# A change to a kernel

A Trainium2 kernel in raw Bass. Each change is traced through the code before it is run; then its result is given, and at the end why.

## The inputs

The reference program's inputs, by name, type and shape:

~~~text
x: float32 [2, 2048, 512]
ctx_1024: float32 [2, 128, 512]
mask_1xSxS2_ff0: float32 [1, 2048, 128]
L0_xattn_kernel_q: float32 [1, 1, 512, 512]
L0_xattn_kernel_k: float32 [1, 1, 512, 512]
L0_xattn_kernel_v: float32 [1, 1, 512, 512]
L0_xattn_bias_q: float32 [512]
L0_xattn_bias_k: float32 [512]
L0_xattn_bias_v: float32 [512]
L0_ffn_weight: float32 [512, 512]
L0_ffn_bias: float32 [512]
L1_xattn_W: float32 [512, 1024]
L1_xattn_b: float32 [512]
L1_ffn_Wg: float32 [512, 16]
L1_ffn_bg: float32 [16]
L1_ffn_w1: float32 [16, 512, 512]
L1_ffn_b1: float32 [16, 1]
L1_ffn_w2: float32 [16, 512, 512]
L1_ffn_b2: float32 [16, 1]
L1_ffn_w3: float32 [16, 512, 512]
L1_ffn_b3: float32 [16, 1]
~~~

## The kernel

This version passes the check below. Parts that the changes do not touch are left out, as marked.

~~~python
from collections import namedtuple
from contextlib import ExitStack
import numpy as np
import concourse.bass as bass
from concourse import mybir
F32 = mybir.dt.float32
F32R = mybir.dt.float32r
FP8 = mybir.dt.float8e4
U32 = mybir.dt.uint32
ALU = mybir.AluOpType
ACT = mybir.ActivationFunctionType
AX_X = mybir.AxisListType.X
P = 128
QBLK = 32
# ... lines 15 to 17 left out
LN_EPS = 1e-5
LOWEST = -3.0e38
def build(nc, io):
    B, S, D = io.x.shape
    KEYS = io.mask_t.shape[0]
    E = io.wg.shape[1]
    TOP = P
    C = D // P
    GRP = 4
    GT = GRP * P
    N = B * S // P
    G = N // GRP
    GB = G // B
    NB = D // QBLK
    SEG = G * E
    ROWS = B * E
    CB = B * KEYS
    assert D == 512 and KEYS == P and SEG == P and C == GRP and S % GT == 0
    ctx = ExitStack()
# ... lines 37 to 43 stand in the diff
        k_top k_cand k_sum k_exp k_tr k_out k_pos a_soft
        a_w d_w g_w p_tok a_thi d_tlo a_h d_hlo p_h p_y d_y
    """.split()
    sm = namedtuple("Semaphores", sem_names)(*[ctx.enter_context(nc.semaphore(n)) for n in sem_names])
# ... lines 48 to 50 left out
    sem_x = [ctx.enter_context(nc.semaphore(f"x_in{i}")) for i in range(XR)]
    sem_mask = [ctx.enter_context(nc.semaphore(f"mask_in{i}")) for i in range(2)]
    sem_seg = [ctx.enter_context(nc.semaphore(f"logits_out{i}")) for i in range(2)]
    sem_bn = [ctx.enter_context(nc.semaphore(f"sums{i}")) for i in range(4)]
    sem_x3 = [ctx.enter_context(nc.semaphore(f"x3_out{i}")) for i in range(2)]
    sem_xn4 = [ctx.enter_context(nc.semaphore(f"xn4_out{i}")) for i in range(2)]
    sem_raw = [ctx.enter_context(nc.semaphore(f"raw_in{i}")) for i in range(RAW)]
    sem_tok = [[ctx.enter_context(nc.semaphore(f"tok_in{i}{b}")) for b in range(B)] for i in range(2)]
    sem_add = [ctx.enter_context(nc.semaphore(f"added{b}")) for b in range(B)]
    top = [-(-nc.sbuf_base // 64) * 64]
    def place(name, shape, dt=F32, at=None):
        size = int(np.prod(shape[1:])) * mybir.dt.size(dt)
        off = top[0] if at is None else at
        if at is None:
            top[0] = off + -(-size // 32) * 32
        return nc.alloc_sbuf_tensor_at(name, shape, dt, offset=off)
    ident = place("ident", [P, P])
# ... lines 68 to 71 left out
    r_all = [place(f"rstd_all{i}", [P, N]) for i in range(2)]
    cgrow = place("logit_shift", [P, B, E])
    eps_exp = place("minus_half", [P, 1])
# ... lines 75 to 77 left out
    at_seg = top[0]
# ... lines 79 to 83 left out
    mv = [place(f"mean_var{i}", [P, slots[i], 2]) for i in range(4)]
    bn6 = [place(f"bn{i}", [P, 2, 6]) for i in range(4)]
    rstd = [place(f"rstd{i}", [P, slots[i], 3]) for i in range(4)]
    amax = place("amax", [P, NB])
    xs = place("xs", [P, NB])
    xrec = place("xrec", [P, NB])
# ... lines 90 to 104 stand in the diff
    x_in = [place(f"x{i}", [P, D]) for i in range(XR)]
    xn1 = place("xn1", [P, D])
    q32 = [place(f"q32_{i}", [P, GT]) for i in range(2)]
    s32 = place("s32", [P, GT])
    s_h, s_l = place("s_h", [P, GT], F32R), place("s_l", [P, GT], F32R)
# ... lines 110 to 114 left out
    at_x2 = top[0]
    x2T = [[place(f"x2T_{i}{n}", [P, C, P], F32R) for n in "hl"] for i in range(2)]
    x2 = [place(f"x2_{i}", [P, D]) for i in range(2)]
    lt = [place(f"lt{i}", [P, GRP, 4 * E]) for i in range(2)]
# ... lines 119 to 122 left out
    at_ab = top[0]
# ... lines 124 to 127 left out
    vbias = place("v_bias", [P, D])
    at_cd = top[0]
    x3 = [place(f"x3_{i}", [P, D]) for i in range(2)]
    xn4 = [place(f"xn4_{i}", [P, D]) for i in range(2)]
    top[0] = at_cd + 16 * 1024
    assert top[0] <= nc.sbuf_usable_end, (top[0], nc.sbuf_usable_end)
# ... lines 134 to 148 stand in the diff
    exps = place("exps", [P, GT])
    pos = place("pos", [P, TOP], U32)
    pack = place("pack", [P, 2 * TOP + 1])
# ... lines 152 to 167 left out
    h_h = [place(f"hT_h{i}", [P, C, B * P], F32R) for i in range(2)]
    h_l = [place(f"hT_l{i}", [P, C, B * P], F32R) for i in range(2)]
    y = [[place(f"y{i}{b}", [P, D]) for b in range(B)] for i in range(2)]
# ... lines 171 to 180 stand in the diff
    def rows_on_all(v, n):
        return v.rearrange("(a n) -> a n", a=1).to_broadcast([P, n])
    def link(eng, ins, sem, chain):
        chain[0] += 1
        ins.then_inc(sem, 1)
        eng.wait_ge(sem, chain[0])
    def three_passes(pe, out, pairs):
        last = None
        n = 0
        for a_h, a_l, b_h, b_l in pairs:
            for a, b in ((a_h, b_h), (a_h, b_l), (a_l, b_h)):
                last = pe.matmul(out, a, b, start=(n == 0), stop=(n == 3 * len(pairs) - 1))
                n += 1
        return last
    def four_transposes(pe, bank, src):
        for c in range(C):
            last = pe.transpose(bank[:, c * P:(c + 1) * P], src[:, c * P:(c + 1) * P], ident[:, :])
# ... lines 198 to 200 left out
    def spread(s, n):
        return s.unsqueeze(2).to_broadcast([P, n, QBLK])
# ... lines 203 to 208 left out
    LAST = N + 3
    def valid(j):
        return 0 <= j < N
    def q_of(n):
# ... lines 213 to 219 stand in the diff
        return g if (k + 1) % GRP == 0 and 0 <= g < G else None
    def parts_of(k):
        g = (k - 6) // GRP
        return g if (k - 6) % GRP == 0 and 0 <= g < G else None
    def logits_of(k):
        return parts_of(k - 1)
    def counts(order):
# ... lines 227 to 235 stand in the diff
        order += [(e, 0), (e - 1, 2), (e, 1)]
    order += [(E - 1, 2)]
    when = {w: i for i, w in enumerate(order)}
    AHEAD = 3
    def lo_done(eng, i):
        if i < AHEAD:
            eng.wait_ge(sm.g_w, i + 1)
        else:
# ... lines 244 to 250 stand in the diff
        eng.wait_ge(sm.a_seg, G)
        for s in range(2):
            eng.wait_ge(sem_x3[s], 16 * (N // 2))
            eng.wait_ge(sem_xn4[s], 16 * (N // 2))
            eng.wait_ge(sem_seg[s], 16 * (G // 2))
    def bank1(j):
        return ps_ta if j in (1, 3) else ps_tb
    def used(eng, i):
        e, layer = order[i]
        if layer == 2:
            eng.wait_ge(sm.p_y, B * (e + 1))
        else:
            eng.wait_ge(sm.p_h, 4 * e + 2 * layer + 2)
# ... lines 264 to 344 left out
    def _(pe):
# ... lines 346 to 348 left out
        def t1(j):
# ... lines 350 to 358 left out
            four_transposes(pe, bank1(j), xn1).then_inc(sm.p_t1, 1)
        def t2(j):
            pe.wait_ge(sm.g_xd, j + 1)
            pe.wait_ge(sm.d_lo1, min(j + 10, N))
            if j >= 1:
                pe.wait_ge(sm.d_lo2, j)
            four_transposes(pe, ps_tb, xd).then_inc(sm.p_t2, 1)
        def t3(j):
            pe.wait_ge(sm.d_x2, j + 1)
# ... lines 368 to 394 stand in the diff
            if g == 0:
                pe.wait_ge(sm.g_set, GS["k23"])
# ... lines 397 to 402 stand in the diff
        def attend(j):
            g, b = j // GRP, batch(j)
            pe.wait_ge(sm.s_lo, g + 1)
            pe.wait_ge(sm.d_x1, j)
            if j == 0:
                pe.wait_ge(sm.a_set, A["k3"])
                pe.wait_ge(sm.d_set, V["v0"])
            if j == N // B:
                pe.wait_ge(sm.d_set, V["v1"])
            three_passes(pe, ps_av[:, :], [(s_h[:, cols(j)], s_l[:, cols(j)], v_h[:, b, :], v_l[:, b, :])])\
                .then_inc(sm.p_av, 1)
        def ffn(j):
            pe.wait_ge(sm.d_lo2, j + 1)
            pe.wait_ge(sm.d_x2, j)
            if j == 0:
                pe.wait_ge(sm.d_set, V["wf3"])
            three_passes(pe, ps_f[:, :], [(xd_h[:, d, :], xd_l[:, d, :], wf_h[:, d, :], wf_l[:, d, :])
                                          for d in range(C)]).then_inc(sm.p_f, 1)
        def mix(j):
            pe.wait_ge(sm.d_lo3, j + 1)
            pe.wait_ge(sm.d_x3, j)
            pe.wait_ge(sm.a_l, j)
            pe.wait_ge(sm.a_s, min(1 + (j + 3) // GRP, G))
            if j == 0:
# ... lines 427 to 445 stand in the diff
            pe.wait_ge(sm.d_lo3, min(GRP * g + 6, N))
            pe.transpose(ps_ta[0:E * GRP, 0:P], lg_t[:, :], ident[:, :]).then_inc(sm.p_seg, 1)
        def keys():
            pe.wait_ge(sm.c_ctx, 16)
            pe.wait_ge(sm.c_wk, 16)
            for c in range(C):
                e = slice(c * P, (c + 1) * P)
                out = (ps_av, ps_f)[c // 2][:, (c % 2) * CB:(c % 2 + 1) * CB]
                for d in range(C):
                    last = pe.matmul(out, stage[1][:, d, e], ctx_raw[:, d, :], start=(d == 0), stop=(d == C - 1))
                last.then_inc(sm.p_set, 1)
        def values(b):
            pe.wait_ge(sm.c_wv, 16)
# ... lines 459 to 468 stand in the diff
            for oc in range(C):
                last = pe.transpose(bank[:, oc * P:(oc + 1) * P], w[:, oc, kc * P:(kc + 1) * P], ident[:, :])
            last.then_inc(sm.p_set, 1)
        def ffn_weights():
            pe.wait_ge(sm.g_set, GS["wf"])
            pe.wait_ge(sm.a_set, A["k3"])
            for kc in range(C):
                if kc == 1:
                    pe.wait_ge(sm.d_set, V["va0"])
                if kc == 3:
                    pe.wait_ge(sm.a_s, 1)
# ... lines 480 to 488 stand in the diff
            pe.wait_ge(sm.g_set, GS["mean"])
# ... lines 490 to 511 stand in the diff
        def mean_row(b):
            pe.wait_ge(sm.d_set, V["cbcol"])
            if b == 1:
                pe.wait_ge(sm.d_lo3, 1)
            for o in range(C):
                last = pe.transpose((ps_c, ps_ta)[b][:, o * P:(o + 1) * P], on_all(o, b), ident[:, :])
            last.then_inc(sm.p_set, 1)
        def gate_shift():
            for b in range(B):
                for o in range(C):
                    last = pe.matmul(ps_s[:, b * E:(b + 1) * E], on_all(o, b), wgf[:, o, 0:E],
                                     start=(o == 0), stop=(o == C - 1))
            last.then_inc(sm.p_set, 1)
# ... lines 525 to 537 left out
        q_chunk(*q_of(1))
        t1(5)
        q_chunk(*q_of(2))
        t1(6)
# ... lines 542 to 557 stand in the diff
            if valid(k - 1):
                ffn(k - 1)
# ... lines 560 to 567 stand in the diff
                q_chunk(*q_units(k)[0])
            elif valid(k - 2):
                pe.wait_ge(sm.a_q, N)
                keep_warm(3 if valid(k) else 6, wq_h, ps_q[0])
            if k == 2:
                mean_row(0)
                gate_shift()
            if valid(k):
                t2(k)
# ... lines 577 to 586 stand in the diff
                logit_rows(logits_of(k))
            if valid(k - 2):
                mix(k - 2)
        phase1_over(pe)
        pe.wait_ge(sm.k_sum, 1)
        pe.transpose(ps[1][:, 0:ROWS], top_i[:, :], ident[0:ROWS, 0:ROWS]).then_inc(sm.k_tr, 1)
        pe.wait_ge(sm.k_out, 1)
        pe.transpose(ps[0][:, 0:ROWS], top_v[:, :], ident[0:ROWS, 0:ROWS]).then_inc(sm.k_tr, 1)
# ... lines 595 to 606 left out
        def hidden(e, layer):
            i = when[(e, layer)]
            wh, wl = weights(i)
            if layer == 0:
                pe.wait_ge(sm.d_tlo, B * (e + 1))
                xh, xl = tok_h, tok_l
            else:
                pe.wait_ge(sm.d_hlo, 4 * e + 2)
                xh, xl = h_h[0], h_l[0]
            for pair in range(2):
# ... lines 617 to 619 left out
                for o in range(2):
                    c = 2 * pair + o
                    f = slice(c * P, (c + 1) * P)
                    last = three_passes(pe, ps_hid[n % 4][:, o * B * P:(o + 1) * B * P],
# ... lines 624 to 654 left out
    def _(act):
        def norm(which, j, src, dst, sem, g_sem):
# ... lines 657 to 659 left out
            scale = r_all[1][:, j:j + 1] if which == 3 else r[:, n, 1:2]
            act.activation(dst[:, :], src[:, :], ACT.Identity, bias=r[:, n, 2:3], scale=scale)\
                .then_inc(sem, 1)
        def hi(sem, dst, src):
            act.activation(dst, src, ACT.Copy).then_inc(sem, 1)
        def setup(what):
            if what in ("wq0", "wq1"):
                half = slice(0, 2) if what == "wq0" else slice(2, 4)
                act.wait_ge(sm.c_wq0 if what == "wq0" else sm.c_wq1, 16)
                hi(sm.a_set, wq_h[:, half, :], stage[0][:, half, :])
            if what in ("k0", "k1", "k2", "k3"):
                act.wait_ge(sm.c_misc, CONSTS)
                c = int(what[1])
                act.wait_ge(sm.p_set, T["k1" if c < 2 else "k3"])
                src = (ps_av, ps_f)[c // 2][:, (c % 2) * CB:(c % 2 + 1) * CB]
                act.activation(k32[:, c, :], src, ACT.Relu, bias=bk[:, c:c + 1])
                act.activation(k_h[:, c, :], src, ACT.Relu, bias=bk[:, c:c + 1]).then_inc(sm.a_set, 1)
            if what in ("v0", "v1"):
                b = int(what[1])
                act.wait_ge(sm.d_set, V["va0" if b == 0 else "va1"])
                act.activation(v_h[:, b, :], v32[:, b, :], ACT.Relu).then_inc(sm.a_set, 1)
            if what in ("wf0", "wf1", "wf2", "wf3"):
                act.wait_ge(sm.p_set, T[what])
                kc = int(what[2])
                hi(sm.a_set, wf_h[:, kc, :], ps_wf[kc][:, :])
# ... lines 685 to 691 stand in the diff
                hi(sm.a_set, cbias[:, b, :], (ps_c, ps_ta)[b][:, :])
        def norm1(j):
            act.wait_ge(sm.p_t1, j)
            norm(0, j, x_in[j % XR], xn1, sm.a_xn1, sm.g_r1)
        def hi1(j):
            act.wait_ge(sm.p_t1, j + 1)
            act.wait_ge(sm.p_q, max(0, GRP * (j // GRP - 1)))
            hi(sm.a_hi1, xT1[j // GRP % 2][0][:, :, cols(j)], in4(bank1(j)))
        def q_relu(g, c, n):
            if n == 0:
                act.wait_ge(sm.c_misc, CONSTS)
            act.wait_ge(sm.p_q, n + 1)
            if n >= 2:
                act.wait_ge(sm.g_qlo, n - 1)
            act.activation(q32[n % 2][:, :], ps_q[n % 2][:, :], ACT.Relu, bias=bq[:, c:c + 1])
            act.wait_ge(sm.p_s, g)
            act.activation(q_h[:, c, :], ps_q[n % 2][:, :], ACT.Relu, bias=bq[:, c:c + 1]).then_inc(sm.a_q, 1)
        def s_relu(g):
            act.wait_ge(sm.p_s, g + 1)
            act.wait_ge(sm.s_lo, g)
            act.activation(s32[:, :], ps_s[:, :], ACT.Relu, scale=float(D) ** -0.5).then_inc(sm.a_s, 1)
# ... lines 713 to 734 left out
        norm1(6)
        q_relu(*q_of(2))
        hi1(6)
# ... lines 738 to 748 stand in the diff
        setup("wf3")
        hi1(9)
# ... lines 751 to 771 stand in the diff
                hi1(j)
# ... lines 773 to 779 stand in the diff
                    act.wait_ge(sem_xn4[j % 2], 16 * (j // 2))
                norm(3, j, x3[j % 2], xn4[j % 2], sm.a_xn4, sm.g_r4)
# ... lines 782 to 787 stand in the diff
                setup("row0")
            j = k
            if valid(j):
                act.wait_ge(sm.p_t2, j + 1)
                act.wait_ge(sm.p_f, j)
                hi(sm.a_hi2, xd_h[:, :, :], in4(ps_tb))
            if k == 0:
                setup("v1")
            j = k + 10
# ... lines 797 to 805 stand in the diff
            if g is not None:
                act.wait_ge(sm.p_seg, g + 1)
                if g == 0:
# ... lines 809 to 833 left out
        def relu(e, layer, pair):
# ... lines 835 to 838 left out
            bias = (b1, b2)[layer][:, e:e + 1]
# ... lines 840 to 864 left out
    def _(dve):
        chain = [0]
        def then(ins):
            link(dve, ins, sm.d_chain, chain)
# ... lines 869 to 872 left out
        def mean_var(which, j, sem):
            dve.wait_ge(sem_bn[which], bn_count[which])
            dve.bn_aggr(mv[which][:, j % slots[which], :], bn6[which][:, j % 2, :]).then_inc(sem, 1)
# ... lines 876 to 878 left out
        def lo(sem, dst, src, hi_part):
            dve.tensor_tensor(dst, src, hi_part, ALU.subtract).then_inc(sem, 1)
        def quantise_scales(am, r75, sc, rec):
            then(dve.tensor_scalar(sc, am, r75, SCALE_FLOOR, ALU.mult, ALU.max))
            then(dve.reciprocal(rec, sc))
        def setup(what):
            if what == "wgc":
                dve.wait_ge(sm.p_set, T["wgm"])
# ... lines 887 to 911 stand in the diff
                dve.tensor_copy(cgrow[:, :, :], ps_s[:, 0:B * E].rearrange("p (b e) -> p b e", b=B))\
                    .then_inc(sm.d_set, 1)
            if what in ("wq0", "wq1"):
                half = slice(0, 2) if what == "wq0" else slice(2, 4)
                dve.wait_ge(sm.a_set, A[what])
                lo(sm.d_set, wq_l[:, half, :], stage[0][:, half, :], wq_h[:, half, :])
            if what in ("va0", "va1"):
# ... lines 919 to 925 stand in the diff
                dve.scalar_tensor_tensor(v_l[:, b, :], v32[:, b, :], 0.0, v_h[:, b, :], ALU.max, ALU.subtract)\
                    .then_inc(sm.d_set, 1)
            w = stage[3][:, :, :].rearrange("p c (n k) -> p (c n) k", k=QBLK)
            am, sc, rec = (t[:, :] for t in wstat)
            if what == "wf scales":
                dve.wait_ge(sm.c_wf, 16)
                then(dve.tensor_reduce(am, w, AX_X, ALU.max, apply_absolute_value=True))
                quantise_scales(am, 1.0 / FP6_MAX, sc, rec)
# ... lines 934 to 942 stand in the diff
                lo(sm.d_set, wf_l[:, kc, :], ps_wf[kc][:, :], wf_h[:, kc, :])
            if what == "mean":
                dve.wait_ge(sm.c_ctx, 16)
                dve.tensor_reduce(csum[:, :], ctx_raw[:, :, :].rearrange("p c (b t) -> p (c b) t", b=B),
                                  AX_X, ALU.add).then_inc(sm.d_set, 1)
        def stats1(j):
            dve.wait_ge(sem_x[j % XR], 16 * (j // XR + 1))
            stats(0, j, x_in[j % XR], sm.d_st1)
        def lo1(j):
            i = j // GRP % 2
            dve.wait_ge(sm.a_hi1, j + 1)
            lo(sm.d_lo1, xT1[i][1][:, :, cols(j)], in4(bank1(j)), xT1[i][0][:, :, cols(j)])
        def s_mask(g):
            dve.wait_ge(sm.a_s, g + 1)
            dve.wait_ge(sem_mask[g % 2], 16 * (g // 2 + 1))
            dve.tensor_tensor(s32[:, :], s32[:, :], mask[g % 2][:, :], ALU.add).then_inc(sm.d_s, 1)
            dve.wait_ge(sm.d_s, g + 1)
            dve.wait_ge(sm.p_av, GRP * g)
# ... lines 961 to 970 left out
        lo1(2)
        lo1(3)
        setup("wgc")
        setup("wq0")
# ... lines 975 to 1000 stand in the diff
            four = slice(GRP * g, GRP * (g + 1))
            both = lt[g % 2]
            then(dve.tensor_tensor(lg_sum[:, :, :], both[:, :, 0:2 * E], both[:, :, 2 * E:4 * E], ALU.add))
            then(dve.tensor_tensor(lg[:, :, :], lg_sum[:, :, E:2 * E],
# ... lines 1005 to 1008 left out
        def logit_scale(g):
            dve.wait_ge(sm.g_r4, GRP * (g + 1))
            dve.wait_ge(sm.p_seg, g)
            four = slice(GRP * g, GRP * (g + 1))
            dve.tensor_tensor(lg_t[:, :].rearrange("p (e a) -> p a e", a=GRP), lg[:, :, :],
                              r_all[1][:, four].unsqueeze(2).to_broadcast([P, GRP, E]), ALU.mult).then_inc(sm.d_lg, 1)
        for k in range(LAST + 1):
            j = k
            if valid(j):
                dve.wait_ge(sm.p_av, j + 1)
# ... lines 1019 to 1025 left out
            if valid(j):
                dve.wait_ge(sm.p_c, j + 1)
                dve.wait_ge(sm.g_x2b, j + 1)
                dve.wait_ge(sm.g_r3, j + 1)
# ... lines 1030 to 1037 stand in the diff
                sums(3, j, x3[j % 2])
# ... lines 1039 to 1045 stand in the diff
                dve.wait_ge(sm.a_xc, k + 1)
                dve.tensor_reduce(amax[:, :], blocks(xc[:, :]), AX_X, ALU.max, apply_absolute_value=True)\
                    .then_inc(sm.d_amax, 1)
            if valid(j):
                mean_var(3, j, sm.d_st4)
            if valid(k):
# ... lines 1052 to 1058 left out
                dve.wait_ge(sm.d_xs, k + 1)
                then(dve.reciprocal(xrec[:, :], xs[:, :]))
                then(dve.tensor_scalar(xrq[:, :], xrec[:, :], r[:, 1:2], -1.0 / FP6_TO_FP8, ALU.mult, ALU.mult))
# ... lines 1062 to 1070 stand in the diff
            if valid(j):
                dve.wait_ge(sm.a_hi3, j + 1)
                lo(sm.d_lo3, x2T[j % 2][1][:, :, :], in4(ps_ta), x2T[j % 2][0][:, :, :])
            j = k + 9
            if valid(j) and k >= 1:
                lo1(j)
# ... lines 1077 to 1083 stand in the diff
                dve.wait_ge(sm.g_x1b, j + 1)
                dve.tensor_tensor(x2[j % 2][:, :], ps_f[:, :], x1[j % 2][:, :], ALU.add).then_inc(sm.d_x2, 1)
                dve.wait_ge(sm.d_x2, j + 1)
                stats(2, j, x2[j % 2], sm.d_st3)
# ... lines 1088 to 1099 left out
            if k == 2:
                setup("cg")
            if valid(k):
# ... lines 1103 to 1108 stand in the diff
        for r in range(TOP // 8):
            now = seg if r == 0 else left[r % 3]
            eight = pack[:, 8 * r:8 * r + 8]
# ... lines 1112 to 1116 left out
            if r == 0:
                dve.tensor_scalar(negm[:, :], pack[:, 0:1], -1.0, None, ALU.mult).then_inc(sm.k_exp, 1)
# ... lines 1119 to 1122 left out
            last = now
        dve.tensor_scalar(pack[:, TOP:2 * TOP], pos[:, :], segbase[:, 0:1], None, ALU.add).then_inc(sm.k_top, 1)
# ... lines 1125 to 1141 left out
        while reach:
            def half(t, h, s=reach):
                return t[:, :].rearrange("p (n h s) -> p n h s", h=2, s=s)[:, :, h, :]
            def part(t, s=reach):
# ... lines 1146 to 1202 left out
        def hidden_lo(e, layer, pair):
# ... lines 1204 to 1206 left out
            part = slice(2 * pair, 2 * pair + 2)
# ... lines 1208 to 1235 left out
    def _(pool):
        chain = [0]
        def then(ins):
            link(pool, ins, sm.g_chain, chain)
        def rstd_of(which, j, d_sem, sem):
# ... lines 1241 to 1248 left out
            if which == 1:
                pool.tensor_scalar(r[:, 2:3], r[:, 1:2], 1.0 / FP6_MAX, None, ALU.mult).then_inc(sem, 1)
            else:
                pool.tensor_scalar(r[:, 2:3], m[:, 0:1], inverse, -1.0, ALU.mult, ALU.mult).then_inc(sem, 1)
        def lo(sem, dst, src, hi_part):
            pool.tensor_tensor(dst, src, hi_part, ALU.subtract).then_inc(sem, 1)
        pool.memset(eps_exp[:, :], -0.5).then_inc(sm.g_set, 1)
        pool.memset(mean_w[:, :], 1.0 / D).then_inc(sm.g_set, 1)
        pool.wait_ge(sm.g_set, GS["half"])
        def q_lo(g, c, n):
            pool.wait_ge(sm.a_q, n + 1)
            lo(sm.g_qlo, q_l[:, c, :], q32[n % 2][:, :], q_h[:, c, :])
        def s_lo(g):
            pool.wait_ge(sm.d_shi, g + 1)
# ... lines 1263 to 1285 stand in the diff
        pool.tensor_tensor(w, wf8[:, :].rearrange("p (n k) -> p n k", k=QBLK), spread(wstat[1][:, :], C * NB),
                           ALU.mult).then_inc(sm.g_set, 1)
        def mix_bias(j):
            pool.wait_ge(sm.p_t3, j + 1)
            pool.wait_ge(sm.d_st3, j + 1)
            if j == 0:
                pool.wait_ge(sm.a_set, A["row0"])
            if j == N // B:
                pool.wait_ge(sm.a_set, A["row1"])
            pool.tensor_tensor(x2[j % 2][:, :], x2[j % 2][:, :], cbias[:, batch(j), :], ALU.add).then_inc(sm.g_x2b, 1)
        for k in range(LAST + 1):
# ... lines 1297 to 1302 left out
            if valid(k):
# ... lines 1304 to 1306 left out
                pool.wait_ge(sm.p_t2, k)
                pool.tensor_tensor(blocks(xd[:, :]), blocks(q8[:, :]), spread(xs64[:, :], NB), ALU.mult)\
                    .then_inc(sm.g_xd, 1)
            if valid(k):
# ... lines 1311 to 1313 left out
                pool.tensor_tensor(x1[k % 2][:, :], x1[k % 2][:, :], fbias[:, :], ALU.add).then_inc(sm.g_x1b, 1)
            if valid(k - 1):
                rstd_of(2, k - 1, sm.d_st3, sm.g_r3)
            g = scores_of(k)
            if g is not None:
# ... lines 1319 to 1328 stand in the diff
        def gather(e):
            if e >= 2:
                pool.wait_ge(sm.p_tok, B * (e - 1))
# ... lines 1332 to 1337 left out
        def add(e):
# ... lines 1339 to 1389 left out
def kernel(**inputs):
# ... lines 1391 to 1400 left out
    for name, a in arrays.items():
        io[name] = nc.dram_tensor(name, a.shape, mybir.dt.from_np(a.dtype), kind="ExternalInput").ap()
    shape = arrays["x"].shape
    io["w"] = [io["w1"], io["w2"], io["w3"]]
    io["out"] = nc.dram_tensor("out", shape, F32, kind="ExternalOutput").ap()
    io["xn4"] = nc.dram_tensor("xn4", (shape[0] * shape[1], shape[2]), F32, kind="Internal").ap()
# ... lines 1407 to 1409 left out
~~~

## The check

Each version is built for the chip and then run in the instruction-level simulator with its race detector on. The run must end, and the outputs must be finite and agree with the reference within bounds. A version can fail by a data race, a semaphore race, a deadlock, NaN or inf, wrong values, a read of memory that it has not written, or a refusal by the build. The simulator fills memory that was never written with NaN and refuses most reads of bytes that still belong to an earlier tile.

## Change 1, to the kernel above

~~~diff
--- before.py
+++ after.py
@@ -37,7 +37,7 @@
     sem_names = """
         c_ident c_misc c_wg c_ctx c_vbias c_late c_wq0 c_wq1 c_wk c_wv c_wf c_wc1 c_wc2
         a_set d_set g_set p_set d_chain g_chain
-        p_av p_t1 p_t2 p_t3 p_q p_f p_c p_s p_l p_seg
+        p_av p_t1 p_t2 p_t3 p_q p_f p_c p_s p_seg
         d_x1 d_st1 d_st2 d_st3 d_st4 d_lo1 d_lo2 d_lo3 d_lg d_x2 d_x3 d_xs d_q8 d_amax d_s d_shi
         a_xn1 a_xc a_xn4 a_hi1 a_hi2 a_hi3 a_q a_s a_l a_seg
         g_r1 g_r2 g_r3 g_r4 g_x1b g_xd g_qlo g_x2b s_lo
@@ -90,15 +90,17 @@
     xrq = place("xrq", [P, NB])
     xs64 = place("xs64", [P, NB])
     wgf = place("wg_pair", [P, C, 2 * E])
-    wgs = place("wg_split", [P, C, 4 * E], F32R)
     ids = place("ids", [P, ROWS], U32)
     vals = place("vals", [P, ROWS])
     phase_base = top[0]
     wq_h, wq_l = place("wq_h", [P, C, D], F32R), place("wq_l", [P, C, D], F32R)
     at_wf = top[0]
     wf_h, wf_l = place("wf_h", [P, C, D], F32R), place("wf_l", [P, C, D], F32R)
-    at_wc = top[0]
-    wc_h, wc_l = place("wc_h", [P, C, D], F32R), place("wc_l", [P, C, D], F32R)
+    HALF = D // 2
+    WIDE = HALF + 2 * E
+    wc_h = place("wc_wg_h", [P, C, 2, WIDE], F32R)
+    at_wcl = top[0]
+    wc_l = place("wc_l", [P, C, D], F32R)
     k_h, k_l = place("kT_h", [P, C, CB], F32R), place("kT_l", [P, C, CB], F32R)
     v_h, v_l = place("v_h", [P, B, D], F32R), place("v_l", [P, B, D], F32R)
     mask = [place(f"mask{i}", [P, GT]) for i in range(2)]
@@ -134,15 +136,17 @@
     KB = 1024
     stage = [place(f"stage{i}", [P, C, D], at=at)
              for i, at in enumerate((at_cd, at_cd + 8 * KB, at_x2 + 8 * KB, at_x2))]
-    ctx_raw = place("ctx_raw", [P, C, CB], at=at_wc + 8 * KB)
-    v32 = place("v32", [P, B, D], at=at_wc + 12 * KB)
+    ctx_raw = place("ctx_raw", [P, C, CB], at=at_wcl)
+    v32 = place("v32", [P, B, D], at=at_wcl + 4 * KB)
     k32 = place("k32", [P, C, CB], at=at_ab + 4 * KB)
     wf8 = place("ffn_w_fp8", [P, C * D], FP8, at=at_ab)
     wstat = [place(f"ffn_w_stat{i}", [P, C * NB], at=at_seg + 256 * i) for i in range(3)]
+    junk = place("mix_w_scaled", [P, C, D], at=at_ab + 4 * KB)
+    crow = place("mix_mean_rows", [B, D], at=at_x2 + 12 * KB)
     csum = place("ctx_sum", [P, C * B], at=at_seg + KB)
     cbcol = place("mix_bias_col", [P, C * B], at=at_seg + KB + 64)
     bccol = place("mix_b_col", [P, C], at=at_seg + KB + 128)
-    w1mean = place("mix_w_mean", [P, C], at=at_seg + KB + 160)
+    w1mean = place("mix_w_minus_mean", [P, C], at=at_seg + KB + 160)
     mean_w = place("mean_w", [P, P], at=at_seg + KB + 512)
     top[0] = phase_base
     left = [place(f"left{i}", [P, GT]) for i in range(3)]
@@ -171,10 +175,13 @@
     assert top[0] <= nc.sbuf_usable_end, (top[0], nc.sbuf_usable_end)
     def banks(*names):
         return [ctx.enter_context(nc.psum_tensor(n, [P, GT], F32)) for n in names]
-    ps = banks(*[f"bank{i}" for i in range(8)])
+    ps = banks(*[f"bank{i}" for i in range(6)])
+    ps_cs = ctx.enter_context(nc.psum_tensor("banks67", [P, 2 * GT], F32))
+    ps += [ps_cs[:, 0:GT], ps_cs[:, GT:2 * GT]]
+    both_halves = ps_cs[:, :].rearrange("p (a n) -> p a n", a=2)
     ps_ta, ps_tb, ps_q, ps_av, ps_f, ps_c, ps_s = ps[0], ps[1], ps[2:4], ps[4], ps[5], ps[6], ps[7]
     ps_wf = (ps_f, ps_c, ps_ta, ps_s)
-    ps_wc = (ps_c, ps_s, ps_ta, ps_c)
+    ps_wc = (ps_c, ps_s, ps_c, ps_s)
     ps_tok, ps_hid, ps_y = ps[0:2], ps[2:6], ps[6:8]
     def chunked(w):
         return w.rearrange("(c p) n -> p c n", p=P)
@@ -213,7 +220,7 @@
         return n // GRP, n % GRP, n
     def q_units(k):
         if k < 3:
-            return {1: [q_of(4), q_of(5)], 2: [q_of(7)]}.get(k, [])
+            return {1: [q_of(5), q_of(6)], 2: [q_of(7)]}.get(k, [])
         return [q_of(k + GRP + 1)] if k + GRP + 1 < N else []
     def scores_of(k):
         g = (k + 1) // GRP
@@ -227,9 +234,9 @@
         at = {what: n + 1 for n, what in enumerate(order.split())}
         at["all"] = len(order.split())
         return at
-    A = counts("wq0 wq1 k0 k1 k2 k3 v0 wf0 wf1 wf2 wf3 v1 wc0 wc1 wc2 wc3 row0 row1")
-    V = counts("wgc wq0 wq1 mean wf8 wcn va0 v0 wf0 wf1 wf2 wf3 va1 wc0 wc1 wc2 v1 w1g wc3 cbcol cg")
-    T = counts("wgm k0 k1 k2 k3 v0 wf0 wf1 wf2 wf3 v1 w1g wc0 wc1 wc2 wc3 col row0 cg row1")
+    A = counts("wq0 wq1 k0 k1 k2 k3 wsum v0 wf0 wf1 wf2 wf3 wcn v1 wc0 wc1 wc2 wc3 crow row0 row1")
+    V = counts("wgc wq0 wq1 wf8 va0 v0 wf0 wf1 wf2 wf3 va1 mean wc0 wc1 v1 w1g wc2 wc3 cbcol cg")
+    T = counts("wgm k0 k1 k2 k3 v0 wf0 wf1 wf2 wf3 v1 wc0 wc1 w1g wc2 wc3 crow col row0 cg row1")
     GS = counts("half mean k01 k23 wf")
     order = [(0, 0), (0, 1)]
     for e in range(1, E):
@@ -244,7 +251,6 @@
             eng.wait_ge(sm.d_w, i - AHEAD + 1)
     def phase1_over(eng):
         eng.wait_ge(sm.p_c, N)
-        eng.wait_ge(sm.p_l, N)
         eng.wait_ge(sm.p_seg, G)
         eng.wait_ge(sm.d_x3, N)
         eng.wait_ge(sm.a_l, N)
@@ -368,27 +374,34 @@
             if j >= 1:
                 pe.wait_ge(sm.d_lo3, j)
             else:
-                pe.wait_ge(sm.d_set, V["wc2"])
+                pe.wait_ge(sm.d_set, V["w1g"])
             if j == 1:
                 pe.wait_ge(sm.a_set, A["row1"])
             if j >= 6:
                 pe.wait_ge(sm.a_seg, (j - 6) // GRP + 1)
             four_transposes(pe, ps_ta, x2[j % 2]).then_inc(sm.p_t3, 1)
-        def q_chunk(g, c, n):
+        def q_chunk(g, c, n, half=None):
             if n == 0:
                 pe.wait_ge(sm.a_set, A["wq1"])
                 pe.wait_ge(sm.d_set, V["wq1"])
             pe.wait_ge(sm.d_lo1, GRP * (g + 1))
             if n >= 2:
                 pe.wait_ge(sm.a_q, n - 1)
-            if n == 4:
+            if n == 5:
                 pe.wait_ge(sm.d_set, V["va1"])
-            if n == 5:
-                pe.wait_ge(sm.d_set, V["w1g"])
             xh, xl = xT1[g % 2]
             e = slice(c * P, (c + 1) * P)
-            three_passes(pe, ps_q[n % 2][:, :], [(wq_h[:, d, e], wq_l[:, d, e], xh[:, d, :], xl[:, d, :])
-                                                 for d in range(C)]).then_inc(sm.p_q, 1)
+            parts = [(wq_h[:, d, e], wq_l[:, d, e], xh[:, d, :], xl[:, d, :]) for d in range(C)]
+            if half is None:
+                three_passes(pe, ps_q[n % 2][:, :], parts).then_inc(sm.p_q, 1)
+            else:
+                for d in (2 * half, 2 * half + 1):
+                    w_hi, w_lo, x_hi, x_lo = parts[d]
+                    pe.matmul(ps_q[n % 2][:, :], w_hi, x_hi, start=(d == 0), stop=False)
+                    pe.matmul(ps_q[n % 2][:, :], w_hi, x_lo, start=False, stop=False)
+                    last = pe.matmul(ps_q[n % 2][:, :], w_lo, x_hi, start=False, stop=(d == C - 1))
+                if half == 1:
+                    last.then_inc(sm.p_q, 1)
         def scores(g):
             b = g // GB
             pe.wait_ge(sm.g_qlo, GRP * (g + 1))
@@ -397,6 +410,7 @@
             if g >= 1:
                 pe.wait_ge(sm.a_s, g)
                 pe.wait_ge(sm.a_l, GRP * g - 3)
+                pe.wait_ge(sm.d_x3, GRP * g - 3)
             keys = slice(b * KEYS, (b + 1) * KEYS)
             three_passes(pe, ps_s[:, :], [(k_h[:, c, keys], k_l[:, c, keys], q_h[:, c, :], q_l[:, c, :])
                                           for c in range(C)]).then_inc(sm.p_s, 1)
@@ -427,19 +441,25 @@
                 pe.wait_ge(sm.d_set, V["cg"])
                 pe.wait_ge(sm.a_set, A["row0"])
             xh, xl = x2T[j % 2]
-            def low(d):
-                last = pe.matmul(ps_c[:, :], xl[:, d, :], wc_h[:, d, :], start=False, stop=False)
-                pe.matmul(ps_s[:, 0:2 * E], xl[:, d, :], wgs[:, d, 0:2 * E], start=False, stop=False)
+            def high(d):
+                for a in range(2):
+                    last = pe.matmul(both_halves[:, a, 0:WIDE], xh[:, d, :], wc_h[:, d, a, :],
+                                     start=(d == 0), stop=(d == C - 1))
                 return last
-            for d in range(C):
-                if d >= 1:
-                    low(d)
-                pe.matmul(ps_c[:, :], xh[:, d, :], wc_h[:, d, :], start=(d == 0), stop=False)
-                both = pe.matmul(ps_s[:, 0:4 * E], xh[:, d, :], wgs[:, d, :], start=(d == 0), stop=(d == C - 1))
-                last = pe.matmul(ps_c[:, :], xh[:, d, :], wc_l[:, d, :], start=False, stop=(d == C - 1))
-                if d == 0:
-                    low(d)
-            both.then_inc(sm.p_l, 1)
+            def low_weights(d):
+                for a in range(2):
+                    pe.matmul(both_halves[:, a, 0:HALF], xh[:, d, :], wc_l[:, d, a * HALF:(a + 1) * HALF],
+                              start=False, stop=False)
+            def low_tokens(d):
+                pe.matmul(both_halves[:, 0, 0:WIDE], xl[:, d, :], wc_h[:, d, 0, :], start=False, stop=False)
+                pe.matmul(both_halves[:, 1, 0:HALF], xl[:, d, :], wc_h[:, d, 1, 0:HALF], start=False, stop=False)
+            high(0)
+            low_weights(0)
+            low_tokens(0)
+            for d in range(1, C):
+                low_tokens(d)
+                low_weights(d)
+                last = high(d)
             last.then_inc(sm.p_c, 1)
         def logit_rows(g):
             pe.wait_ge(sm.d_lg, g + 1)
@@ -459,10 +479,10 @@
             if b == 0:
                 pe.wait_ge(sm.d_set, V["wgc"])
             else:
-                pe.wait_ge(sm.a_q, 3)
+                pe.wait_ge(sm.a_q, 4)
             keys = slice(b * KEYS, (b + 1) * KEYS)
             for d in range(C):
-                last = pe.matmul((ps_c, ps_q[0])[b][:, :], ctx_raw[:, d, keys], stage[2][:, d, :],
+                last = pe.matmul((ps_c, ps_q[1])[b][:, :], ctx_raw[:, d, keys], stage[2][:, d, :],
                                  start=(d == 0), stop=(d == C - 1))
             last.then_inc(sm.p_set, 1)
         def turned(bank, w, kc):
@@ -480,9 +500,10 @@
                 turned(ps_wf[kc], stage[3], kc)
         def mix_weights(kc):
             if kc == 0:
+                pe.wait_ge(sm.a_set, A["wcn"])
                 pe.wait_ge(sm.d_set, V["wf3"])
-            if kc == 3:
-                pe.wait_ge(sm.d_set, V["wc0"])
+            if kc == 2:
+                pe.wait_ge(sm.d_set, V["wc1"])
             turned(ps_wc[kc], stage[0], kc)
         def gate_means():
             pe.wait_ge(sm.c_wg, 16)
@@ -490,22 +511,23 @@
             for d in range(C):
                 last = pe.matmul(ps_c[:, 0:E], mean_w[:, :], wgf[:, d, 0:E], start=(d == 0), stop=(d == C - 1))
             last.then_inc(sm.p_set, 1)
-        def mix_gate(chunks):
-            pe.wait_ge(sm.d_set, V["wcn"])
-            pe.wait_ge(sm.a_q, 4)
-            for c in chunks:
+        def mix_gate():
+            for c in range(C):
                 for o in range(C):
-                    last = pe.matmul(ps_q[1][:, c * E:(c + 1) * E], stage[0][:, o, c * P:(c + 1) * P],
+                    last = pe.matmul(ps_ta[:, c * E:(c + 1) * E], stage[0][:, o, c * P:(c + 1) * P],
                                      wgf[:, o, 0:E], start=(o == 0), stop=(o == C - 1))
-            if chunks[-1] == C - 1:
-                last.then_inc(sm.p_set, 1)
+            last.then_inc(sm.p_set, 1)
+        def mean_rows():
+            pe.wait_ge(sm.c_wc2, 16)
+            pe.wait_ge(sm.d_set, V["wc3"])
+            for d in range(C):
+                last = pe.matmul(ps_s[0:B, :], csum[:, d * B:(d + 1) * B], stage[1][:, d, :],
+                                 start=(d == 0), stop=(d == C - 1))
+            last.then_inc(sm.p_set, 1)
         def mean_columns():
-            pe.wait_ge(sm.c_wc2, 16)
-            pe.wait_ge(sm.d_set, V["wc1"])
+            pe.wait_ge(sm.a_set, A["crow"])
             for o in range(C):
-                for d in range(C):
-                    last = pe.matmul(ps_s[:, o * B:(o + 1) * B], stage[1][:, d, o * P:(o + 1) * P],
-                                     csum[:, d * B:(d + 1) * B], start=(d == 0), stop=(d == C - 1))
+                last = pe.transpose(ps_s[:, o * B:(o + 1) * B], crow[:, o * P:(o + 1) * P], ident[0:B, 0:B])
             last.then_inc(sm.p_set, 1)
         def on_all(o, b):
             return cbcol[:, o * B + b:o * B + b + 1].to_broadcast([P, P])
@@ -542,16 +564,16 @@
         q_chunk(*q_of(3))
         t1(7)
         values(0)
+        scores(0)
         t1(8)
-        scores(0)
         ffn_weights()
         attend(0)
         t1(9)
         values(1)
         attend(1)
-        mix_gate((0, 1))
+        q_chunk(*q_of(4), half=0)
         t2(0)
-        mix_gate((2, 3))
+        q_chunk(*q_of(4), half=1)
         for k in range(1, LAST + 1):
             if valid(k - 2):
                 t3(k - 2)
@@ -560,8 +582,11 @@
             if valid(k + 9):
                 t1(k + 9)
             if k == 1:
-                for kc in range(3):
-                    mix_weights(kc)
+                mix_weights(0)
+                mix_weights(1)
+                mix_gate()
+            if k == 2:
+                mean_columns()
             if scores_of(k) is not None:
                 scores(scores_of(k))
             if q_units(k):
@@ -577,10 +602,10 @@
             if valid(k + 1):
                 attend(k + 1)
             if k == 1:
+                mix_weights(2)
+                mix_weights(3)
                 q_chunk(*q_units(k)[1])
-                mix_weights(3)
-                q_chunk(*q_of(6))
-                mean_columns()
+                mean_rows()
             if k == 2:
                 mean_row(1)
             if logits_of(k) is not None:
@@ -685,7 +710,23 @@
             if what in ("wc0", "wc1", "wc2", "wc3"):
                 act.wait_ge(sm.p_set, T[what])
                 kc = int(what[2])
-                hi(sm.a_set, wc_h[:, kc, :], ps_wc[kc][:, :])
+                hi(sm.a_set, wc_h[:, kc, :, 0:HALF], ps_wc[kc][:, :].rearrange("p (a n) -> p a n", a=2))
+            if what == "wsum":
+                act.wait_ge(sm.c_wc1, 16)
+                act.wait_ge(sm.g_set, GS["k23"])
+                for c in range(C):
+                    last = act.activation(junk[:, c, :], stage[0][:, c, :], ACT.Copy, scale=-1.0 / D,
+                                          accum_out=w1mean[:, c:c + 1])
+                last.then_inc(sm.a_set, 1)
+            if what == "wcn":
+                act.wait_ge(sm.a_set, A["wsum"])
+                for c in range(C):
+                    last = act.activation(stage[0][:, c, :], stage[0][:, c, :], ACT.Identity, bias=w1mean[:, c:c + 1],
+                                          scale=1.0)
+                last.then_inc(sm.a_set, 1)
+            if what == "crow":
+                act.wait_ge(sm.p_set, T["crow"])
+                act.activation(crow[:, :], ps_s[0:B, :], ACT.Copy, scale=1.0 / KEYS).then_inc(sm.a_set, 1)
             if what in ("row0", "row1"):
                 act.wait_ge(sm.p_set, T[what])
                 b = int(what[3])
@@ -738,11 +779,12 @@
         norm1(7)
         q_relu(*q_of(3))
         hi1(7)
+        setup("wsum")
         norm1(8)
         setup("v0")
+        s_relu(0)
         hi1(8)
         norm1(9)
-        s_relu(0)
         setup("wf0")
         setup("wf1")
         setup("wf2")
@@ -751,21 +793,23 @@
         for k in range(LAST + 1):
             j = k - 3
             if valid(j):
-                act.wait_ge(sm.p_l, j + 1)
+                act.wait_ge(sm.p_c, j + 1)
                 if j // GRP >= 2:
                     act.wait_ge(sm.d_lg, j // GRP - 1)
-                act.activation(lt[j // GRP % 2][:, j % GRP, :], ps_s[:, 0:4 * E], ACT.Copy).then_inc(sm.a_l, 1)
+                four = lt[j // GRP % 2][:, j % GRP, :].rearrange("p (a n) -> p a n", a=2)
+                act.activation(four, both_halves[:, :, HALF:WIDE], ACT.Copy).then_inc(sm.a_l, 1)
             j = k
             if valid(j):
                 act.wait_ge(sm.d_st2, j + 1)
                 act.wait_ge(sm.d_q8, j)
                 act.activation(xc[:, :], x1[j % 2][:, :], ACT.Identity, bias=mv[1][:, j % 4, 0:1], scale=-1.0)\
                     .then_inc(sm.a_xc, 1)
+            if k == 0:
+                setup("wcn")
             j = k - 2
             if valid(j):
                 act.wait_ge(sm.p_t3, j + 1)
                 act.wait_ge(sm.p_c, max(0, j - 1))
-                act.wait_ge(sm.p_l, max(0, j - 1))
                 hi(sm.a_hi3, x2T[j % 2][0][:, :, :], in4(ps_ta))
             j = k + 9
             if valid(j) and k >= 1:
@@ -773,7 +817,6 @@
             if k == 1:
                 setup("wc0")
                 setup("wc1")
-                setup("wc2")
             j = k - 3
             if valid(j):
                 if j >= 2:
@@ -782,6 +825,8 @@
             g = scores_of(k)
             if g is not None:
                 s_relu(g)
+            if k == 1:
+                q_relu(*q_of(4))
             if q_units(k):
                 q_relu(*q_units(k)[0])
             if k == 2:
@@ -797,9 +842,10 @@
             if valid(j):
                 norm1(j)
             if k == 1:
+                setup("wc2")
+                setup("wc3")
                 q_relu(*q_units(k)[1])
-                setup("wc3")
-                q_relu(*q_of(6))
+                setup("crow")
             if k == 2:
                 setup("row1")
             g = logits_of(k)
@@ -887,25 +933,20 @@
                 lo(sm.d_set, wgf[:, :, 0:E], wgf[:, :, 0:E], ps_c[:, 0:E].unsqueeze(1).to_broadcast([P, C, E]))
             if what == "w1g":
                 dve.wait_ge(sm.p_set, T["w1g"])
-                then(dve.tensor_copy(wgf[:, :, E:2 * E], ps_q[1][:, 0:C * E].rearrange("p (c e) -> p c e", c=C)))
-                then(dve.tensor_copy(wgs[:, :, 0:2 * E], wgf[:, :, :]))
-                lo(sm.d_set, wgs[:, :, 2 * E:4 * E], wgf[:, :, :], wgs[:, :, 0:2 * E])
-            if what == "wsum":
-                dve.wait_ge(sm.c_wc1, 16)
-                then(dve.tensor_reduce(w1mean[:, :], stage[0][:, :, :], AX_X, ALU.add))
-                then(dve.tensor_scalar(w1mean[:, :], w1mean[:, :], 1.0 / D, None, ALU.mult))
-            if what == "wcn":
-                lo(sm.d_set, stage[0][:, :, :], stage[0][:, :, :], w1mean[:, :].unsqueeze(2).to_broadcast([P, C, D]))
+                then(dve.tensor_copy(wgf[:, :, E:2 * E], ps_ta[:, 0:C * E].rearrange("p (c e) -> p c e", c=C)))
+                then(dve.tensor_copy(wc_h[:, :, 0, HALF:WIDE], wgf[:, :, :]))
+                lo(sm.d_set, wc_h[:, :, 1, HALF:WIDE], wgf[:, :, :], wc_h[:, :, 0, HALF:WIDE])
             if what in ("wc0", "wc1", "wc2", "wc3"):
                 kc = int(what[2])
                 dve.wait_ge(sm.a_set, A[what])
-                lo(sm.d_set, wc_l[:, kc, :], ps_wc[kc][:, :], wc_h[:, kc, :])
+                halves = lambda t: t.rearrange("p (a n) -> p a n", a=2)
+                lo(sm.d_set, halves(wc_l[:, kc, :]), halves(ps_wc[kc][:, :]), wc_h[:, kc, :, 0:HALF])
             if what == "cbcol":
                 dve.wait_ge(sm.c_late, LATE)
                 dve.wait_ge(sm.p_set, T["col"])
-                dve.scalar_tensor_tensor(cbcol[:, :].rearrange("p (c b) -> p c b", b=B),
-                                         ps_s[:, 0:C * B].rearrange("p (c b) -> p c b", b=B), 1.0 / KEYS,
-                                         bccol[:, :].unsqueeze(2).to_broadcast([P, C, B]), ALU.mult, ALU.add)\
+                dve.tensor_tensor(cbcol[:, :].rearrange("p (c b) -> p c b", b=B),
+                                  ps_s[:, 0:C * B].rearrange("p (c b) -> p c b", b=B),
+                                  bccol[:, :].unsqueeze(2).to_broadcast([P, C, B]), ALU.add)\
                     .then_inc(sm.d_set, 1)
             if what == "cg":
                 dve.wait_ge(sm.p_set, T["cg"])
@@ -919,7 +960,7 @@
                 b = int(what[2])
                 dve.wait_ge(sm.c_vbias, 16)
                 dve.wait_ge(sm.p_set, T["v0" if b == 0 else "v1"])
-                dve.tensor_tensor(v32[:, b, :], (ps_c, ps_q[0])[b][:, :], vbias[:, :], ALU.add).then_inc(sm.d_set, 1)
+                dve.tensor_tensor(v32[:, b, :], (ps_c, ps_q[1])[b][:, :], vbias[:, :], ALU.add).then_inc(sm.d_set, 1)
             if what in ("v0", "v1"):
                 b = int(what[1])
                 dve.wait_ge(sm.a_set, A[what])
@@ -934,9 +975,11 @@
                 then(dve.tensor_scalar(rec, rec, 1.0 / FP6_TO_FP8, None, ALU.mult))
                 then(dve.tensor_scalar(sc, sc, FP6_TO_FP8, None, ALU.mult))
             if what == "wf8":
-                dve.tensor_tensor(wf8[:, :].rearrange("p (n k) -> p n k", k=QBLK), w, spread(rec, C * NB),
-                                  ALU.mult, saturate=False)\
-                    .then_inc(sm.d_set, 1)
+                for c in range(C):
+                    part = slice(c * NB, (c + 1) * NB)
+                    last = dve.tensor_tensor(wf8[:, c * D:(c + 1) * D].rearrange("p (n k) -> p n k", k=QBLK),
+                                             w[:, part, :], spread(rec[:, part], NB), ALU.mult, saturate=False)
+                last.then_inc(sm.d_set, 1)
             if what in ("wf0", "wf1", "wf2", "wf3"):
                 kc = int(what[2])
                 dve.wait_ge(sm.a_set, A[what])
@@ -975,26 +1018,22 @@
         setup("wq1")
         stats1(4)
         stats1(5)
-        setup("mean")
         setup("wf scales")
         lo1(4)
         stats1(6)
+        stats1(7)
+        lo1(5)
+        stats1(8)
+        stats1(9)
+        lo1(6)
         setup("wf8")
-        lo1(5)
-        stats1(7)
-        setup("wsum")
-        lo1(6)
-        stats1(8)
-        setup("wcn")
         lo1(7)
-        stats1(9)
         setup("va0")
         setup("v0")
-        lo1(8)
         s_mask(0)
         s_lo_first()
         setup("wf0")
-        setup("wf1")
+        lo1(8)
         def logit_parts(g):
             dve.wait_ge(sm.a_l, GRP * (g + 1))
             dve.wait_ge(sm.g_r3, GRP * (g + 1))
@@ -1030,8 +1069,9 @@
                 if j >= 2:
                     dve.wait_ge(sem_x3[j % 2], 16 * (j // 2))
                     dve.wait_ge(sm.a_xn4, j - 1)
-                dve.scalar_tensor_tensor(x3[j % 2][:, :], ps_c[:, :], r_all[0][:, j:j + 1], x2[j % 2][:, :],
-                                         ALU.mult, ALU.add).then_inc(sm.d_x3, 1)
+                halves = lambda t: t[:, :].rearrange("p (a n) -> p a n", a=2)
+                dve.scalar_tensor_tensor(halves(x3[j % 2]), both_halves[:, :, 0:HALF], r_all[0][:, j:j + 1],
+                                         halves(x2[j % 2]), ALU.mult, ALU.add).then_inc(sm.d_x3, 1)
             j = k - 3
             if valid(j):
                 dve.wait_ge(sm.d_x3, j + 1)
@@ -1039,7 +1079,7 @@
             if logits_of(k) is not None:
                 logit_scale(logits_of(k))
             if k == 0:
-                lo1(9)
+                setup("wf1")
             if k == 1:
                 stats1(10)
             if valid(k):
@@ -1062,9 +1102,11 @@
                 dve.tensor_tensor(blocks(q8[:, :]), blocks(xc[:, :]), spread(xrq[:, :], NB), ALU.mult, saturate=False)\
                     .then_inc(sm.d_q8, 1)
             if k == 0:
+                lo1(9)
                 setup("wf2")
                 setup("wf3")
                 setup("va1")
+                setup("mean")
             if k == 2:
                 setup("cbcol")
             j = k - 2
@@ -1077,7 +1119,6 @@
             if k == 1:
                 setup("wc0")
                 setup("wc1")
-                setup("wc2")
             j = k - 1
             if valid(j):
                 dve.wait_ge(sm.p_f, j + 1)
@@ -1103,6 +1144,7 @@
                 dve.wait_ge(sm.a_hi2, k + 1)
                 lo(sm.d_lo2, xd_l[:, :, :], in4(ps_tb), xd_h[:, :, :])
             if k == 1:
+                setup("wc2")
                 setup("wc3")
         phase1_over(dve)
         last = seg
@@ -1263,23 +1305,27 @@
             lo(sm.s_lo, s_l[:, :], s32[:, :], s_h[:, :])
         def rstd1(j):
             rstd_of(0, j, sm.d_st1, sm.g_r1)
+        def rstd1_pair(j):
+            r, m = rstd[0][:, j:j + 2, :], mv[0][:, j:j + 2, :]
+            pool.wait_ge(sm.d_st1, j + 2)
+            then(pool.tensor_scalar(r[:, :, 0], m[:, :, 1], LN_EPS, None, ALU.add))
+            then(pool.tensor_tensor(r[:, :, 1], r[:, :, 0], eps_exp[:, :].to_broadcast([P, 2]), ALU.pow))
+            then(pool.tensor_tensor(r[:, :, 2], m[:, :, 0], r[:, :, 1], ALU.mult))
+            pool.tensor_scalar(r[:, :, 2], r[:, :, 2], -1.0, None, ALU.mult).then_inc(sm.g_r1, 2)
         rstd1(0)
         rstd1(1)
         rstd1(2)
         rstd1(3)
-        rstd1(4)
-        rstd1(5)
+        rstd1_pair(4)
         for h in range(2):
             half = slice(2 * h, 2 * h + 2)
             pool.wait_ge(sm.a_set, A["k1" if h == 0 else "k3"])
             lo(sm.g_set, k_l[:, half, :], k32[:, half, :], k_h[:, half, :])
-        rstd1(6)
         q_lo(*q_of(0))
-        rstd1(7)
+        rstd1_pair(6)
         q_lo(*q_of(1))
-        rstd1(8)
+        rstd1_pair(8)
         q_lo(*q_of(2))
-        rstd1(9)
         q_lo(*q_of(3))
         pool.wait_ge(sm.d_set, V["wf8"])
         w = stage[3][:, :, :].rearrange("p c (n k) -> p (c n) k", k=QBLK)
@@ -1319,10 +1365,10 @@
                 s_lo(g)
             if valid(k + 10):
                 rstd1(k + 10)
+            if k == 1:
+                q_lo(*q_of(4))
             for unit in q_units(k):
                 q_lo(*unit)
-            if k == 1:
-                q_lo(*q_of(6))
             if k == 2:
                 mix_bias(0)
         phase1_over(pool)
~~~

### Trace

1. Hunks in order.
- `p_l` goes from the semaphore list.
- `wgs` goes. `wc_h` becomes `[P, C, 2, WIDE]`, and `ctx_raw` and `v32` move to `at_wcl`.
- `junk` (at_ab+4K) and `crow` (at_x2+12K) are placed.
- Banks 6 and 7 become one tensor, `ps_cs`, with view `both_halves`. `ps_wc` alternates `ps_c`, `ps_s`.
- `q_units`, `A`, `V` and `T` are reordered.
- Shared by all engines: `phase1_over`. PE: `t3`, `q_chunk` halves, `scores`, `mix`, `values(1)` on `ps_q[1]`, `mix_weights`, `mix_gate` on `ps_ta`, `mean_rows`, `mean_columns`, and the main order.
- ACT: `wc*`, `wsum`, `wcn`, `crow`, and the logit copy from both banks.
- DVE: `w1g`, `wc*`, `cbcol`, `va1`, `wf8` in four parts, order, and x3 from both banks.
- Pool: `rstd1_pair`, and `q_lo` order.

2. Do the count tables match the issue order?
- PE: values(0), wf0 to wf3, values(1). At k=1: wc0, wc1, w1g, wc2, wc3, crow. At k=2: col, row0, cg, row1. This equals `T`.
- ACT: wsum, v0, wf0 to wf3, wcn (k=0), v1, wc0, wc1, wc2, wc3, crow, row0, row1. This equals `A`.
- DVE: wf8, va0, v0, wf0, then wf1, wf2, wf3, va1, mean at k=0, wc0 and wc1 at k=1, wc2 and wc3 at the end of k=1. The calls for v1 and w1g are in left-out lines. The table puts them between wc1 and wc2, which fits lines 1088 to 1099.

3. Space. G·E=128, N=4G. The view `[P, GRP, 4 * E]` of `lt` gives the new copy shape (2, 2E). Removing `wgs` frees 16E floats per partition. `wc_h` grows from 4·512 to 4·2·(256+2E), also 16E floats. The sum is unchanged, and `phase_base` moves down. `WIDE` must fit one 512-float bank, so 2E ≤ 256, which holds because E ≤ 128.

4. Is `mix` still the same sum? `high(0)` starts both banks, so each bank's bits are cleared once. `low_weights` adds xh·wc_l on the 256 mix columns. `low_tokens` adds xl·wc_h to both halves and xl·(gate high) to bank 6 only. The gate low part gets only xh. The old code had the same terms: xh on all 4E columns and xl on 0:2E. Everything between has `start=False`, and `high(3)` comes last, so `p_c` follows all of them; matmuls complete in order.

5. Does `scores(g)` overwrite live mix data in bank 7? At k=4g-1 the mixes issued so far are 0 to 4g-4, which is 4g-3 of them. `pe.wait_ge(sm.d_x3, GRP * g - 3)` and the `a_l` wait cover both readers. Afterwards mix(4g-3) waits `a_s` ≥ 1+g. For g=1 this is d_x3 ≥ 1 and a_s ≥ 2. DVE reaches x3(0) at k=3 without needing scores(1) on the printed lines.

6. Setup banks. `mix_weights(0)` waits `V["wf3"]`, which frees `ps_c`, `ps_s` and `ps_ta`. kc=2 waits `V["wc1"]`, after both banks are read. `mix_gate` uses `ps_ta`, freed again by `t3(0)` through `V["w1g"]`. `mean_rows` waits `V["wc3"]`. `mean_columns` waits `A["crow"]`. `values(1)` on `ps_q[1]` waits a_q 4, and q_of(5) waits `va1`. The split q_of(4) accumulates in `ps_q[0]`, while `t2(0)` between the halves writes `ps_tb`. No bank is reused early.

7. Overlays. ACT's `junk` write over `k32` waits `GS["k23"]`, after Pool read it. What else lies under `junk` up to at_ab+12K is partly in left-out lines. `wc_l` chunks 0 and 1 cover `ctx_raw`: DVE's own `mean` precedes them, with DVE's `then` waits at k=1 in between, and values(1) precedes wc0 in `T`. Chunks 2 and 3 cover `v32`, read by v1 before wc2 by the table. `crow` covers `lt` bytes (x2T 8K, x2 4K, then lt). It is read by PE at k=2, and the first `lt` write waits `p_c` 1, after mix(0).

8. The mean path. `wsum` writes -mean through `scale=-1.0 / D` and `accum_out`; `wcn` waits `A["wsum"]` and adds it as bias, giving w-mean. `mean_rows` yields [B, 512], scaled by 1/KEYS in `crow`. The transposes put columns at o·B, so `cbcol` now only adds the bias. Arithmetic agrees.

9. Is there a cycle? At k=1, PE runs wc0, wc1, gate, q5, t2(1), attend(2), wc2. kc=2 needs DVE wc1, which needs ACT wc1, issued before q_relu(4). q_relu(6) needs g_qlo ≥ 5; the wait of Pool's q_lo(4) itself is for q_relu(4). t2(1) needs q8(1) and lo1(10), both ahead of DVE wc0. Before the loop, scores(0) needs q_lo(3), and Pool's pair(8) needs stats1(9), which DVE issues before lo1(6). No circle appears in the printed waits.

10. `rstd1_pair` indexes `j:j+2` without a modulus, so slots[0] must be at least 10. That line is left out. The last step adds 2 to `g_r1`. The Trainium skill's overview states that compute semaphores step by 1, which makes this line a refusal risk. The thresholds j+1 are met either way, since both tiles are finished.

11. Readers of banks 6 and 7. ACT: `act.wait_ge(sm.p_c, j + 1)`, then a read of `both_halves[:, :, HALF:WIDE]`. DVE: `dve.wait_ge(sm.p_c, j + 1)`, `g_x2b`, `g_r3`, then a read of `both_halves[:, :, 0:HALF]`. Neither waits for the other. Formerly ACT read bank 7 and DVE read bank 6. Columns are disjoint and neither access writes, so no value depends on their order. On silicon the Trainium skill's PSUM page counts two engines reading one bank and quadrant at once as a collision, so the pair is a hazard on the chip. Every PE write around it is ordered by `d_x3` and `a_l`.

12. Weighing. Counts, buffers, arithmetic and writes are ordered. The riskiest access is the paired ACT and DVE read of step 11. Against overwriting it is closed by mix's `d_x3` and `a_l` waits; against each other it stays unordered, and matters only if the check treats two reads as a bank conflict. The step of 2 on `g_r1` comes next. With no unordered write found, a pass is somewhat more likely than not, with a bank conflict as the leading alternative.

Verdict before the run: it passes the check (chance of passing: 56 in 100).

### Result

The version failed with a data race.

~~~text
PsumBankConflict: PSUM bank conflict (core 0): DVE READ(banks67) and the earlier Activation READ(banks67) both use PSUM bank 6, partitions 0-31, and nothing orders them: the earlier instruction is Activation instruction #82 and engine DVE is only synchronized with Activation instructions through #79.
Prior Instruction I-6106 : ACT Activation wait:S[p_c]>=1 out=[dt.float32@lt0_126_set:[[256, 128], [1, 64]]] in=[dt.float32@banks67_set+256:[[1024, 128], [512, 2], [1, 32]], 0, 1, 0] func=ActivationFunctionType.Copy  update:S[a_l]++1
Current Instruction I-7639 : DVE TensorScalarPtr wait:S[g_r3]>=1 out=[dt.float32@x3_0_140_set:[[512, 128], [1, 512]]] in=[dt.float32@banks67_set:[[1024, 128], [512, 2], [1, 256]], dt.float32@rstd_all0_54_set:[[32, 128], [1, 1]], dt.float32@x2_0_124_set:[[512, 128], [1, 512]]] op0=AluOpType.mult reverse0=False op1=AluOpType.add reverse1=False apply_transpose=False is_tensor_scalar_addr=False is_scalar_tensor_tensor=True is_tensor_tensor_scan=False negate_second_output=False  update:S[d_x3]++1
~~~

## Trying a fix

Step 11 found this unordered pair: Activation #82 (I-6106) is the `lt` copy after `p_c` 1; DVE's I-7639 is the x3 read of `banks67`, synchronized only through #79. A `d_x3` wait before the copy orders both banks.

~~~diff
--- before.py
+++ after.py
@@ -795,4 +795,5 @@
             if valid(j):
                 act.wait_ge(sm.p_c, j + 1)
+                act.wait_ge(sm.d_x3, j + 1)
                 if j // GRP >= 2:
                     act.wait_ge(sm.d_lg, j // GRP - 1)
~~~

ACT now reads banks 6 and 7 only after DVE's x3(j) read. For j=0 DVE is synchronized only through #79, so x3 does not need copy #82, and no cycle arises there. `mix` and `scores` keep waits on both readers. The new risk is a deadlock if the left-out call of `logit_parts` precedes x3, since it waits `a_l`; it likely stands later. A hidden second fault also weighs, yet passing is more likely. Chance of passing: 77 in 100.

The patched version passed the check.

The run confirms that the `d_x3` wait ends the reported conflict without a deadlock; the patched version was not run on a chip. The patch cures the pair: copy j now waits for x3(j), and x3(j+1) comes after copy j, since `mix(j+1)` already waits for `a_l`. ACT's `xc` and `hi3` work of that iteration queues behind the wait. The forecast's place for the `logit_parts` call was a guess at left-out lines.

## Why change 1 failed

The deciding rule is in the Trainium skill's PSUM page: two engines on one bank and quadrant collide, reads against reads included, disjoint columns too. Before the change ACT read `ps_s` and DVE read `ps_c`, which were separate banks, so the missing order between them did no harm. A chip would be harmed if the reads overlapped: that page measured the error on every execute with overlapping streams, and mostly wrong data for colliding readers.

The trace in hindsight. Step 11 found the exact pair and wrote "Neither waits for the other", then let it go with "neither access writes, so no value depends on their order". Step 12 added that it "matters only if the check treats two reads as a bank conflict". By the PSUM page both claims are false for a chip: colliding reads can return wrong values, so the missing order matters there whatever the check does. The result reports this bank conflict as a data race, a kind of failure that the check lists. The two printed wait lists and the two `both_halves` slices showed the pair, and the message settles that no wait in left-out lines orders it; the forecast should have been a failure by a data race.

Step 12's "no unordered write found" applied the test for ordinary memory to PSUM. Step 10's refusal risk from the step of 2 on `g_r1` did not occur: the patch leaves that line alone and the patched version passed, though the simulator does not settle it for a chip. The counts in step 2 hold on the printed lines.

To carry over. When a change lets ScalarE and VectorE access the same PSUM bank and quadrant, check that semaphore waits order the two accesses against each other, reads included, and not only each against the matmul; disjoint columns and the absence of a write do not excuse the pair.
